# A change to a kernel

A Trainium2 kernel in raw Bass. Each change is traced through the code before it is run; then its result is given, and at the end why.

## The inputs

From the reference program:

~~~python
kernel_name = 'mk_seq_postln_d2_jaxref_r8_7fea7b'
~~~

The reference program's inputs, by name, type and shape:

~~~text
L0_attn_x: float32 [8, 256, 256]
L0_attn_in_proj_w: float32 [768, 256]
L0_attn_in_proj_b: float32 [768]
L0_attn_short_w: float32 [768, 1, 3]
L0_attn_short_b: float32 [768]
L0_attn_mlp_w0: float32 [64, 3]
L0_attn_mlp_b0: float32 [64]
L0_attn_sin_freq: float32 [1, 64]
L0_attn_mlp_w1: float32 [64, 64]
L0_attn_mlp_b1: float32 [64]
L0_attn_mlp_w2: float32 [64, 64]
L0_attn_mlp_b2: float32 [64]
L0_attn_mlp_w3: float32 [256, 64]
L0_attn_filter_bias: float32 [256]
L0_attn_out_proj_w: float32 [256, 256]
L0_attn_out_proj_b: float32 [256]
L0_ffn_W1: float32 [1024, 256]
L0_ffn_W2: float32 [256, 1024]
L0_ffn_W3: float32 [1024, 256]
L1_attn_Wq: float32 [256, 256]
L1_attn_Wk: float32 [256, 64]
L1_attn_Wv: float32 [256, 64]
L1_attn_Wo: float32 [256, 256]
L1_ffn_w_gate: float32 [256, 64]
L1_ffn_w_shared_up: float32 [256, 128]
L1_ffn_w_shared_down: float32 [64, 256]
L1_ffn_w_up: float32 [64, 256, 64]
L1_ffn_w_down: float32 [64, 32, 256]
~~~

## The kernel

This version passes the check below. Parts that the changes do not touch are left out, as marked.

~~~python
from contextlib import ExitStack
import concourse.bass as bass
from concourse import mybir
F32 = mybir.dt.float32
F32R = mybir.dt.float32r
BF16 = mybir.dt.bfloat16
U32 = mybir.dt.uint32
I32 = mybir.dt.int32
ALU = mybir.AluOpType
ACT = mybir.ActivationFunctionType
AX_X = mybir.AxisListType.X
P = 128
NB, L, D = 8, 256, 256
TOK = NB * L
LT = L // P
# ... lines 16 to 23 left out
E, EH, HS = 64, 32, 64
TOPK, CAP = 6, 128
EPT = P // EH
ET = E // EPT
# ... lines 28 to 41 left out
ROUNDS = 4
ROW_BANKS = (1, 3, 4, 7)
RTOK = TOK // ROUNDS
GROUPS = ET
XBUF, YBUF = 4, 3
DENSE = NB - 1
# ... lines 48 to 50 left out
def mixed_kernel(nc, x, xT, w_in, conv, mlp, w_out, b_out, w1, w3, w2, wqv, wo, wgate, ident_in, mats, decay, wexp,
                 out):
    with ExitStack() as ctx:
# ... lines 54 to 63 left out
        xtok = keep_sb("xtok", [P, NB * LT, D])
# ... lines 65 to 78 left out
        before = keep_sb("before", [P, E], BF16)
# ... lines 80 to 84 left out
        gshared = keep_sb("gshared", [HS, RTOK])
        vshared = keep_sb("vshared", [HS, RTOK])
# ... lines 87 to 90 left out
        dests_both = keep_sb("dests", [P, 2, LT, TOPK])
# ... lines 92 to 132 left out
        slot_int, own_int, dest_int = x3s[:, 0, 0:E].bitcast(I32), x3s[:, 0, E:2 * E].bitcast(I32), \
            x3s[:, 1, 0:LT * TOPK].bitcast(I32)
# ... lines 135 to 156 left out
        rs2 = sb("rs2", [P, LT, HQ + HKV])
        qpad = sb("qpad", [P, LT, G, HKV, 2, DH], F32R)
        kpad = sb("kpad", [P, LT, 2, HKV, 2, DH], F32R)
        identr = sb("identr", [P, P], F32R)
        vaug = sb("vaug", [P, LT, HKV, 32])
        QT = sb("QT", [P, G, L], F32R)
        KT = sb("KT", [P, 2, L], F32R)
        yT = sb("yT", [P, G, L])
        ynT = yT[:, 0:DT, :]
        rden = sb("rden", [P, LT, G, HKV])
        store_q = sb("store_q", [P, LT * G * P])
        sq, = views(store_q, (LT, QV))
        qn, kn = views(store_q, (LT, HQ * DH), (LT, HKV * DH))
        ytok, = views(store_q, (LT, HQ * DH))
        arg, turns, hf = lnC[0:FO, 0, :], lnC[0:FO, 1, :], lnC_in[0:FO, 0, :]
        layers_memory.close()
        def d_sb(name, shape, dt=F32):
            return keep_sb("mix_" + name, shape, dt)
        wex = d_sb("wex", [P, ET + 1, 3 * D])
        hshared = d_sb("hshared", [HS, TOK])
        gx = d_sb("gx", [P, XBUF, EPT, RW])
        gxT = d_sb("gxT", [P, 2, 2, 2 * D])
        gth = d_sb("gth", [P, 2, CAP])
        gh = d_sb("gh", [P, 2, CAP])
        gy = d_sb("gy", [P, YBUF, EPT, D])
        mine = d_sb("mine", [P, ET, EPT, TOPK])
        both = d_sb("both", [P, ET, EPT, 2, TOPK])
        gate_dest = d_sb("gate_dest", [P, ET, EPT, 2])
        where = d_sb("where", [P, ET, EPT], U32)
        parts = wex[:, 0:ET, :].rearrange("p (n t a) w -> p n t (a w)", n=4, t=LT)
        in_gx = gx.rearrange("p x e r -> p (x e r)")[:, 0:LT * TOPK * D].rearrange("p (t w) -> p t w", t=LT)
        in_gy = gy.rearrange("p y e d -> p (y e d)").rearrange("p (t w) -> p t w", t=LT)
        in_xT = x3T[:, :, 0:TOPK * D]
        back = [in_gx, in_gy, in_xT, parts[:, 0], parts[:, 1], parts[:, 2], parts[:, 3]]
        layers_end = d_sb("layers_end", [P, 320])
        dth = d_sb("dth", [P, 2, L])
        dh = d_sb("dh", [P, 2, L])
# ... lines 194 to 199 stand in the diff
        ps = ctx.enter_context(nc.psum_tensor("ps", [P, 8, 512], F32))
        bank = [ps[:, n, :] for n in range(8)]
        s_mat, s_filt, s_conv, s_u, s_wout, s_x, s_xT, s_w2l, s_wc = (sem("s_" + n) for n in (
            "mat", "filt", "conv", "u", "wout", "x", "xT", "w2l", "wc"))
        s_decay = sem("s_decay")
        s_wb = [sem("s_w1"), sem("s_w3")]
        s_zero, s_sent, s_wex = sem("s_zero"), sem("s_sent"), sem("s_wex")
        s_wexs = sem("s_wexs")
        s_gx = [sem(f"s_gx{n}") for n in range(XBUF)]
        s_gy = [sem(f"s_gy{n}") for n in range(YBUF)]
        s_back = [sem(f"s_back{n}") for n in range(DENSE)]
        s_out = [sem(f"s_out{n}") for n in range(2)]
        i_dve, i_pool, i_pe, i_act = (sem("i_" + n) for n in ("dve", "pool", "pe", "act"))
        i_w13hi, i_w13 = sem("i_w13hi"), sem("i_w13")
        i_w2 = sem("i_w2")
        i_w2pe = sem("i_w2pe")
        i_w2done = sem("i_w2done")
        i_bias2 = sem("i_bias2")
        i_zero = sem("i_zero")
        i_ids = sem("i_ids")
        i_pads = sem("i_pads")
        i_bout = sem("i_bout")
        names = """a_full a_proj a_free a_u a_conv a_vT a_vtok a_Vr a_Yr a_Yi a_yx a_ln a_x1hi a_x1T a_dve a_pool a_var
                   a_rstd a_kept a_Vi b_full b_free b_th b_g b_h b_ln b_x2T b_dve b_pool b_var b_rstd
                   b_kept c_qv c_sq c_ms c_rs c_q c_v c_qt c_qtc c_ktc c_s c_p c_pv c_y c_den c_ssum c_yn c_wo c_ss
                   c_rms c_wod c_tr c_x3 c_dve c_pool r_pool r_var r_rstd r_kept r_ln c_lg c_sc c_pick c_pos c_key
# ... lines 226 to 232 stand in the diff
                self.eng, self.s, self.per, self.n = eng, s, per, 0
            def begin(self, b):
                if self.n and self.per is None:
                    self.per = self.n
                self.b, self.n = b, 0
            def link(self, ins):
                self.n += 1
                ins.then_inc(self.s, 1)
            def settle(self):
                self.eng.wait_ge(self.s, self.n if self.per is None else self.b * self.per + self.n)
        def at(eng, name, b, k, per):
            eng.wait_ge(S[name], b * per + k)
        def ago(eng, name, b, k, per):
            if not (isinstance(b, int) and b == 0):
                eng.wait_ge(S[name], (b - 1) * per + k)
        def hold():
            nc.vector.memset(scratch[:, :], 0.0)
        def tiles(b):
            return bass.ds(b * LT, LT)
        def toks(b):
            return bass.ds(b * L, L)
        def halves(t):
            return t.rearrange("p (a n) -> p a n", a=2)
        ORDER = """R.ln1 A.u0 A.c0 B.up0 R.ln2 C.qv A.u1 A.c1 B.up1 R.tr A.u2 A.c2 R.logit B.up2 B.up3 C.q A.vT B.up4
                   B.up5 A.real C.qt A.imag S.send B.up6 C.s0 B.up7 C.s1 A.mix C.p0 C.s2 R.route B.down0 B.down1
                   A.back R.pos C.p1 R.slot A.out C.s3 C.p2 C.p3 A.ln1 A.ln2 B.down2 C.den B.down3 B.ln1 C.spread
                   B.ln2 A.tr R.copy C.out0 C.out1 C.square B.tr""".split()
        FIRST = """F.0 F.1 A.u0 A.u1 F.2 A.c0 A.c1 A.u2 F.3 F.8 A.vT F.12 A.c2 A.real F.4 F.5 A.imag A.Yr F.6 N.u0 N.u1
                   A.mix F.13 N.e0 N.c0 A.back N.e1 N.c1 F.14 A.out N.u2 A.ln1 F.15 A.ln2 F.7 A.tr N.e2""".split()
        SECOND = """F.10 A.vT B.up0 A.real B.up1 A.imag F.11 B.up2 B.up3 F.9 A.Yr B.up4 B.up5 A.mix B.up6 B.up7 A.c2
                    A.back B.down0 B.down1 A.out A.ln1 A.ln2 B.down2 B.down3 B.ln1 A.tr B.ln2 B.tr""".split()
        LAST_BUT_ONE = """R.ln1 B.up0 R.ln2 C.qv B.up1 R.tr B.up2 R.logit B.up3 S.send C.q B.up4 C.qt B.up5
                          B.up6 C.s0 C.s1 C.p0 C.s2 R.route B.up7 B.down0 B.down1 R.pos C.p1 R.slot R.copy C.s3
                          T.early C.p2 C.p3 C.den B.down2 B.down3 C.spread B.ln1 C.out0 C.out1 B.ln2 C.square
                          B.tr""".split()
        LAST = """R.ln1 C.qv R.ln2 S.rest C.nw C.q R.tr R.logit R.copy H.0 H.e0 R.route R.pos C.qt H.1 R.slot C.kt C.s0
                  H.d0 C.s1 T.send C.p0 C.s2 C.p1 K.0 C.s3 C.p2 H.e1 C.p3 H.d1 H.2 H.e2 C.den H.d2 K.1 C.spread C.out0
                  C.out1 C.square X.begin""".split()
        EXPERTS = """R.ln1 K.2 X.first R.ln2 X.1 R.tr R.logit X.2 R.route R.pos X.3 R.gates H.3""".split() + \
            [f"X.{n}" for n in range(LAG, GROUPS + LAG + 1)]
        def layers(eng, steps, after_first=None):
# ... lines 274 to 284 left out
            with eng.Fori(4, NB) as i:
                turn(i, i - 1, i - 2, i - 3, i - 4)
            turn(None, NB - 1, NB - 2, NB - 3, NB - 4, LAST_BUT_ONE)
            turn(None, None, NB - 1, NB - 2, NB - 3, LAST)
            turn(None, None, None, NB - 1, None, EXPERTS)
        def sent_before(eng, b):
            if not (isinstance(b, int) and b in (0, NB - 2)):
                eng.wait_ge(s_sent, b * 16 * LT * TOPK)
        def first_two_through(eng):
            at(eng, "a_kept", NB - 1, 1, 1)
            at(eng, "b_kept", NB - 1, 1, 1)
            at(eng, "b_x2T", NB - 1, 1, 1)
        def message_of(b):
            return (send_6, slots_6) if isinstance(b, int) and b == NB - 2 else (send, slots)
# ... lines 299 to 302 left out
        def at_last(b):
            return isinstance(b, int) and b == NB - 1
# ... lines 305 to 312 left out
        def _(sp):
# ... lines 314 to 319 left out
            sp.dma_start(xtok[:, :, :], x).then_inc(s_x, 16)
# ... lines 321 to 332 left out
            sp.dma_start(routed.rearrange("(p r) w -> p r w", p=P),
                         zero[:, 0:D].unsqueeze(1).broadcast_to([P, TOK * TOPK // P, D])).then_inc(s_zero, 16)
            first_two_through(sp)
            sp.dma_start(wex[:, ET, :], wexp[ET, :, 0:3 * D]).then_inc(s_wexs, 16)
            sp.dma_start(wex[:, 0:ET, :], wexp[0:ET, :, 0:3 * D].rearrange("j p w -> p j w")).then_inc(s_wex, 16)
            sp.wait_ge(s_sent, DENSE * 16 * LT * TOPK)
# ... lines 339 to 348 left out
            at(sp, "h_up", ROUNDS - 1, 1, 1)
            for b in range(DENSE):
                if b >= 3:
                    sp.wait_ge(S["q_dn"], 4 * (b - 2))
                rows = routed[b * L * TOPK:(b + 1) * L * TOPK, :].rearrange("(t p k) d -> p t (k d)", p=P, k=TOPK)
                sp.dma_start(back[b], rows).then_inc(s_back[b], 16)
            for n in range(2):
                sp.wait_ge(s_out[n], 16 * (NB // 2))
        @block.scalar
        def _(act):
# ... lines 359 to 376 left out
            def a_u(b, part):
# ... lines 378 to 380 left out
                for q in range(2):
                    m = 4 - 2 * part + q
                    nc.scalar.activation(u[:, m, 2:L + 2], columns[:, q, :], ACT.Identity,
                                         bias=bin_sb[:, m:m + 1])
                    last = nc.scalar.activation(uc[:, m, :], columns[:, q, :], ACT.Identity,
                                                bias=bias2[:, m:m + 1], scale=sw[:, 2, m:m + 1])
# ... lines 387 to 400 left out
            def b_th(b, h):
# ... lines 402 to 406 left out
                nc.scalar.activation(th[:, h % 2, :], bank[1 + h % 2][:, 0:L], ACT.Tanh, scale=0.5)\
# ... lines 408 to 412 left out
            def c_sq(b):
                at(act, "c_qv", b, 1, 1)
                ago(act, "c_ssum", b, 1, 1)
                for t in range(LT):
                    last = nc.scalar.activation(sq[:, t, :], bank[3 + t][:, 0:QV], ACT.Square, scale=DH ** -0.5)
# ... lines 418 to 440 left out
            def c_ss(b):
                at(act, "c_wo", b, 1, 1)
                at(act, "c_ms", b, 1, 1)
                for t in range(LT):
                    last = nc.scalar.activation(sq[:, t, 0:D], halves(bank[5])[:, t, :], ACT.Square,
                                                scale=D ** -0.5)
# ... lines 447 to 460 left out
            def c_sc(b):
                at(act, "c_lg", b, 1, 1)
                ago(act, "c_pick", b, 1, 1)
                nc.scalar.activation(rep[:, :, :], bank[5][:, 0:LT * E].rearrange("p (t e) -> p t e", t=LT),
                                     ACT.Tanh, scale=0.5).then_inc(S["c_sc"], 1)
            def h_act(r):
# ... lines 467 to 470 left out
                nc.scalar.activation(gshared[:, :], shared_bank(r)[0:HS, :], ACT.Tanh, scale=0.5).then_inc(S["h_th"], 1)
                nc.scalar.activation(vshared[:, :], shared_bank(r)[HS:2 * HS, :], ACT.Copy).then_inc(S["h_v"], 1)
            steps = {**{f"F.{k}": lambda _, k=k: f_sine(k) for k in range(3)}, "A.u0": lambda b: a_u(b, 0),
# ... lines 474 to 477 left out
                     **{f"H.e{r}": lambda _, r=r: h_act(r) for r in range(ROUNDS - 1)}, "H.3": lambda _: h_act(ROUNDS - 1),
# ... lines 479 to 490 left out
            def g_tanh(j):
# ... lines 492 to 494 left out
                nc.scalar.activation(gth[:, j % 2, :], bank[0][:, 0:CAP], ACT.Tanh, scale=0.5)\
                    .then_inc(S["g_th"], 1)
            def g_rows(j):
# ... lines 498 to 501 left out
                for i in (0, 1):
                    last = nc.scalar.activation(gy[:, j % YBUF, i, :], bank[ROW_BANKS[i]][:, 0:D], ACT.Copy,
                                                scale=gate_dest[:, j, i, 0:1])
                last.then_inc(S["g_ya"], 1)
            def q_tanh(k):
                act.wait_ge(S["q_up"], k + 1)
                if k >= 2:
                    act.wait_ge(S["q_g"], k - 1)
                nc.scalar.activation(dth[:, k % 2, :], bank[5][:, 0:L], ACT.Tanh, scale=0.5).then_inc(S["q_th"], 1)
            def q_widen(k):
                if k == 0:
                    at(act, "c_gates", 0, 1, 1)
                if k >= 2:
                    act.wait_ge(S["q_gt"], k - 1)
                nc.scalar.activation(wide[:, k % 2, :, :].rearrange("p t (e h) -> p t e h", e=EPT),
                                     kept[:, :, k * EPT:(k + 1) * EPT].unsqueeze(3).broadcast_to([P, LT, EPT, EH]),
                                     ACT.Copy).then_inc(S["q_wide"], 1)
            def x_begin():
                g_half(0, 0)
                g_half(0, 1)
            def x_step(n):
                if LAG <= n < GROUPS + LAG:
                    q_tanh(n - LAG)
                if n + 1 < GROUPS:
                    g_half(n + 1, 0)
                if n < GROUPS:
                    g_tanh(n)
                if 2 <= n <= GROUPS:
                    g_rows(n - 1)
                if n + 1 < GROUPS:
                    g_half(n + 1, 1)
                if LAG <= n < GROUPS + LAG - 1:
                    q_widen(n - LAG + 1)
            steps["R.gates"] = lambda _: q_widen(0)
            def x_first():
                g_tanh(0)
                g_half(1, 0)
                g_half(1, 1)
                g_rows(0)
            steps["X.begin"] = lambda _: x_begin()
            steps["X.first"] = lambda _: x_first()
# ... lines 543 to 548 stand in the diff
        def _(pe):
            mm, tr = nc.tensor.matmul, nc.tensor.transpose
            ident = ident_sb[:, :]
            def f_pe(k):
                if k == 0:
                    pe.wait_ge(s_filt, 16)
                    mm(bank[3][0:FO, 0:L], m0, pos_sb, start=True, stop=True).then_inc(i_pe, 1)
                elif k < 3:
                    pe.wait_ge(i_act, k)
                    mm(bank[3][0:FO, 0:L], (m1, m2)[k - 1], hf, start=True, stop=True).then_inc(i_pe, 1)
                elif k == 3:
                    pe.wait_ge(i_act, 3)
                    for t in range(LT):
                        last = mm(halves(bank[3])[:, t, :], hf[:, t * P:(t + 1) * P], m3, start=True, stop=True)
                    last.then_inc(i_pe, 1)
                else:
                    pe.wait_ge(i_dve, 20)
                    pe.wait_ge(s_mat, 32)
                    for q, (first, wide) in enumerate((("cos_t", "cos_w"), ("msin_t", "msin_w"))):
                        view = halves(bank[1 + q])
                        mm(view[:, 0, :], mat[first], taps[:, 0, :], start=True, stop=True)
                        mm(view[:, 1, :], mat[first], taps[:, 1, :], start=True, stop=False)
                        mm(view[:, 1, :], mat[wide], taps[:, 0, :], start=False, stop=True).then_inc(i_pe, 1)
            def hadamard():
                pe.wait_ge(i_w2, 6)
                at(pe, "a_u", 1, 3, 3)
                at(pe, "a_vtok", 1, 1, 1)
                for q in range(HT // 2):
                    mm(bank[4 + q][:, :], mat["had"], w2_tmp[:, 2 * q:2 * q + 2, :].rearrange("p a d -> p (a d)"),
                       start=True, stop=True).then_inc(i_w2pe, 1)
            def loaded():
                pe.wait_ge(i_w13, 4)
                pe.wait_ge(s_wc, 160)
                pe.wait_ge(s_xT, 16)
            def a_u(b, part):
                if at_first(b):
                    if part == 0:
                        pe.wait_ge(s_u, 32)
                elif at_second(b):
# ... lines 588 to 591 left out
                for q in range(2):
                    m = 4 - 2 * part + q
                    for c in range(DT):
                        last = mm(halves(a_bank(b, part))[:, q, :], win[:, c, m * P:(m + 1) * P], xT0[:, c, toks(b)],
# ... lines 596 to 603 left out
            def a_vT(b):
                if at_first(b):
                    at(pe, "a_u", 0, 1, 3)
                elif at_second(b):
# ... lines 608 to 613 left out
                for t in range(LT):
                    for m in range(DT):
                        last = tr(halves(a_bank(b, 3))[:, t, m * P:(m + 1) * P], vT[:, m, t * P:(t + 1) * P], ident)
                last.then_inc(S["a_full"], 1)
            def a_dft(b, k):
# ... lines 619 to 622 left out
                last = mm(bank[0][:, :], mat[("cos_t", "msin_t")[k]],
                          vtok[:, :, :].rearrange("p t d -> p (t d)"), start=True, stop=True)
                last.then_inc(S["a_full"], 1)
            def a_idft(b):
# ... lines 627 to 629 left out
                for m in range(DT):
                    for t in range(LT):
                        o = halves(bank[0])[:, m, t * P:(t + 1) * P]
                        mm(o, Yr[:, t, m * P:(m + 1) * P], mat["icos"], start=True, stop=False)
                        last = mm(o, Yi[:, t, m * P:(m + 1) * P], mat["imsin"], start=False, stop=True)
                last.then_inc(S["a_full"], 1)
            def a_out(b):
# ... lines 637 to 640 left out
                for t in range(LT):
                    for m in range(DT):
                        last = mm(halves(bank[0])[:, t, :], yx[:, m, t * P:(t + 1) * P], wout[:, m, :],
                                  start=m == 0, stop=m == DT - 1)
                last.then_inc(S["a_full"], 1)
            def turn_rows(dst, src, b, normed):
                for t in range(LT):
                    at(pe, normed, b, t + 1, 2)
                    for m in range(DT):
                        last = tr(halves(dst)[:, m, t * P:(t + 1) * P], src[:, t, m * P:(m + 1) * P], ident)
# ... lines 651 to 654 left out
            def b_up(b, h):
# ... lines 656 to 659 left out
                elif h == 0:
# ... lines 661 to 663 left out
                for q in range(2):
                    for n, (w, v) in enumerate(((w13hi, x1hi), (w13hi, x1lo), (w13lo, x1hi))):
                        for c in range(DT):
                            last = mm(halves(bank[1 + h % 2])[:, q, :], w[:, q, c, h * P:(h + 1) * P], v[:, c, :],
                                      start=c + n == 0, stop=c == DT - 1 and n == 2)
                last.then_inc(S["b_full"], 1)
            def b_down(b, part):
# ... lines 671 to 674 left out
                for h in hidden:
                    last = mm(halves(bank[1])[:, t, :], hT[:, h, t * P:(t + 1) * P], w2_sb[:, h, :],
# ... lines 677 to 684 left out
            def c_qv(b):
                at(pe, "b_x2T", b, 1, 1)
                ago(pe, "c_yn", b, 2, 2)
                for t in range(LT):
                    for c in range(DT):
                        last = mm(bank[3 + t][:, 0:QV], x2T[:, c, t * P:(t + 1) * P], wqv_sb[:, c, :],
                                  start=c == 0, stop=c == DT - 1)
                last.then_inc(S["c_qv"], 1)
            def c_qt(b):
                at(pe, "c_v", b, 1, 1)
                ago(pe, "c_sc", b, 1, 1)
                for t in range(LT):
                    at(pe, "c_q", b, t + 1, 2)
                    for g in range(G):
                        mm(halves(bank[5 + g // 2])[:, g % 2, t * P:(t + 1) * P],
                           qpad[:, t, g, :, :, :].rearrange("p h s d -> p (h s d)"), identr[:, :], start=True, stop=True)
                    for s in range(2):
                        last = mm(halves(bank[7])[:, s, t * P:(t + 1) * P],
# ... lines 703 to 705 left out
            def c_s(b, n):
# ... lines 707 to 712 left out
                for s in range(2):
                    for h in range(HKV):
                        r = slice(32 * h, 32 * h + 32)
                        last = mm(bank[3 + h][:, :], KT[r, s, t * P:(t + 1) * P],
# ... lines 717 to 720 left out
            def c_pv(b, n):
                if n == 2:
                    at(pe, "c_y", b, 1, 2)
                for i in range(4):
                    if i % 2 == 0:
                        at(pe, "c_p", b, 2 * n + 1 + i // 2, 8)
                    last = mm(bank[7][32 * i:32 * i + 32, :], vaug[:, n % 2, i, :], prob[n % 2][:, i, :],
                              start=n % 2 == 0, stop=n % 2 == 1, skip_group_check=True)
                last.then_inc(S["c_pv"], 1)
            def c_den(b):
                at(pe, "c_y", b, 2, 2)
                at(pe, "c_p", b, 8, 8)
                for t in range(LT):
                    for g in range(G):
                        last = tr(bank[3 + t][:, g * P:(g + 1) * P], yT[:, g, t * P:(t + 1) * P], ident)
                last.then_inc(S["c_den"], 1)
            def c_back(b):
                for t in range(LT):
                    at(pe, "c_yn", b, t + 1, 2)
                    for m in range(DT):
                        last = tr(halves(bank[6])[:, m, t * P:(t + 1) * P], ytok[:, t, m * P:(m + 1) * P], ident)
                last.then_inc(S["c_back"], 1)
            def c_wo(b, t):
                at(pe, "c_ynT", b, 1, 1)
                for m in range(DT):
                    last = mm(halves(bank[5])[:, t, :], ynT[:, m, t * P:(t + 1) * P], wo_sb[:, m, :],
# ... lines 747 to 752 left out
            def c_lg(b):
                at(pe, "c_x3", b, 1, 2)
                for t in range(LT):
                    for c in range(DT):
                        last = mm(bank[5][:, t * E:(t + 1) * E], x3s[:, c, t * P:(t + 1) * P], wg_sb[:, c, :],
                                  start=c == 0, stop=c == DT - 1)
                last.then_inc(S["c_lg"], 1)
            def c_pos(b):
                at(pe, "c_pick", b, 1, 1)
                there = bank[2]
                if isinstance(b, int) and b == DENSE:
                    there = bank[6]
                    at(pe, "k_add", ROUNDS - 2, 1, 2)
                if isinstance(b, int) and b >= NB - 2:
                    at(pe, "b_x2T", NB - 1, 1, 1)
# ... lines 768 to 773 left out
                mm(there[:, 0:E], trib[:, :], picked[:, 0, :], start=True, stop=False)
                mm(there[:, 0:E], onesb[:, :], before[:, :], start=False, stop=True)
                mm(there[:, E:2 * E], trib[:, :], picked[:, 1, :], start=True, stop=False)
                mm(there[:, E:2 * E], onesb[:, :], picked[:, 0, :], start=False, stop=False)
                mm(there[:, E:2 * E], onesb[:, :], before[:, :], start=False, stop=True).then_inc(S["c_pos"], 1)
            def h_pe(r):
# ... lines 780 to 783 left out
                if r == 2:
                    at(pe, "h_h", 0, 1, 1)
                    at(pe, "k_add", 0, 1, 2)
                elif r == 3:
                    at(pe, "c_key", DENSE, 1, 1)
                for c in range(DT):
                    last = mm(shared_bank(r)[:, :], wex[:, ET, c * P:(c + 1) * P], x3T[:, c, r * RTOK:(r + 1) * RTOK],
                              start=c == 0, stop=c == DT - 1)
                last.then_inc(S["h_up"], 1)
            def k_pe(r):
                at(pe, "h_h", r, 1, 1)
                if r == 0:
                    at(pe, "c_key", NB - 2, 1, 1)
                elif r == 1:
                    at(pe, "k_add", 0, 2, 2)
                else:
                    at(pe, "k_add", 1, 1, 2)
                for b in (2 * r, 2 * r + 1):
                    for t in range(LT):
                        n = b * LT + t
                        last = mm(halves(added_bank(b))[:, t, :], hshared[:, n * P:(n + 1) * P],
                                  wex[0:HS, ET, 2 * D:3 * D], start=True, stop=True)
                last.then_inc(S["k_mm"], 1)
            steps = {**{f"K.{n}": lambda _, n=n: k_pe(n) for n in range(ROUNDS - 1)},
# ... lines 808 to 810 left out
                     "A.real": lambda b: a_dft(b, 0), "A.imag": lambda b: a_dft(b, 1), "A.back": a_idft,
# ... lines 812 to 815 left out
                     "R.pos": c_pos, **{f"H.{r}": lambda _, r=r: h_pe(r) for r in range(ROUNDS)},
# ... lines 817 to 819 left out
            def g_turn(j, h):
                if h == 0:
                    pe.wait_ge(s_gx[j % XBUF], 16 * (j // XBUF + 1))
                if j == 0 and h == 0:
                    at(pe, "k_add", 1, 2, 2)
                else:
                    pe.wait_ge(S["g_x"], 2 * j + h)
                for i in (0, 1):
                    for c in range(DT):
                        last = tr(bank[2][:, (i * DT + c) * P:(i * DT + c + 1) * P],
                                  gx[:, j % XBUF, 2 * h + i, c * P:(c + 1) * P], ident)
                last.then_inc(S["g_tr"], 1)
            def g_up(j):
                if j == 0:
                    pe.wait_ge(s_wex, 16)
                    at(pe, "h_h", ROUNDS - 2, 1, 1)
# ... lines 836 to 838 left out
                for q in range(2):
                    for c in range(DT):
                        for i in range(EPT):
                            cols = slice(q * D + c * P + i * EH, q * D + c * P + (i + 1) * EH)
                            n = (i % 2 * DT + c) * CAP
                            last = mm(bank[0][i * EH:(i + 1) * EH, q * CAP:(q + 1) * CAP], wex[:, j, cols],
                                      gxT[:, j % 2, i // 2, n:n + CAP], start=c == 0, stop=c == DT - 1,
                                      skip_group_check=True)
                last.then_inc(S["g_up"], 1)
            def g_down(j):
                pe.wait_ge(S["g_h"], j + 1)
                if j == 0:
                    at(pe, "k_add", ROUNDS - 2, 2, 2)
# ... lines 852 to 854 left out
                for i in range(EPT):
                    k = slice(i * EH, (i + 1) * EH)
                    last = mm(bank[ROW_BANKS[i]][:, 0:D], gh[k, j % 2, :], wex[k, j, 2 * D:3 * D], start=True, stop=True)
                last.then_inc(S["g_dn"], 1)
            def q_up(k):
                if k == 0:
                    at(pe, "c_x3", DENSE, 2, 2)
                    at(pe, "c_sc", DENSE, 1, 1)
                else:
                    pe.wait_ge(S["q_v"], k)
                for q in range(2):
                    for c in range(DT):
                        last = mm(halves(bank[5])[:, q, :], wex[:, k, q * D + c * P:q * D + (c + 1) * P],
                                  x3T[:, c, DENSE * L:(DENSE + 1) * L], start=c == 0, stop=c == DT - 1)
                last.then_inc(S["q_up"], 1)
            def q_gates(k):
# ... lines 871 to 874 left out
                for t in range(LT):
                    last = tr(bank[0][:, D + t * P:D + (t + 1) * P], wide[:, k % 2, t, :], ident)
                last.then_inc(S["q_gt"], 1)
            def q_down(k):
                if k == 0:
                    at(pe, "h_h", ROUNDS - 1, 1, 1)
                    for t in range(LT):
                        n = DENSE * LT + t
                        mm(halves(bank[6])[:, t, :], hshared[:, n * P:(n + 1) * P], wex[0:HS, ET, 2 * D:3 * D],
                           start=t == 0, stop=False, skip_group_check=True)
                pe.wait_ge(S["q_h"], k + 1)
                for t in range(LT):
                    last = mm(halves(bank[6])[:, t, :], dh[:, k % 2, t * P:(t + 1) * P], wex[:, k, 2 * D:3 * D],
                              start=False, stop=k == ET - 1, skip_group_check=True)
                last.then_inc(S["q_dn"], 1)
            def x_begin():
                g_turn(0, 0)
                g_turn(0, 1)
            def x_step(n):
                if LAG <= n < GROUPS + LAG:
                    q_up(n - LAG)
                if n + 1 < GROUPS:
                    g_turn(n + 1, 0)
                if LAG <= n < GROUPS + LAG:
                    q_gates(n - LAG)
                if n < GROUPS:
                    g_up(n)
                if 2 <= n <= GROUPS:
                    g_down(n - 1)
                if n + 1 < GROUPS:
                    g_turn(n + 1, 1)
                if n > LAG:
                    q_down(n - LAG - 1)
            def x_first():
                g_up(0)
                g_turn(1, 0)
                g_turn(1, 1)
                g_down(0)
            steps["X.begin"] = lambda _: x_begin()
            steps["X.first"] = lambda _: x_first()
# ... lines 915 to 934 stand in the diff
            setup = Chain(dve, i_dve)
            setup.begin(0)
            dve.wait_ge(s_conv, 16)
            V.memset(u[:, :, 0:2], 0.0).then_inc(i_bias2, 1)
            V.tensor_tensor(bias2[:, :], bin_sb, sw[:, 2, :], ALU.mult).then_inc(i_bias2, 1)
            dve.wait_ge(i_bias2, 2)
            V.tensor_tensor(bias2[:, :], bias2[:, :], sbias, ALU.add).then_inc(i_bias2, 1)
            dve.wait_ge(s_filt, 16)
            def f_argument(k):
                dve.wait_ge(i_pe, k + 1)
                setup.link(V.tensor_scalar(arg, bank[3][0:FO, 0:L], mb[:, k:k + 1], mb[:, 3:4], ALU.add, ALU.mult))
                setup.settle()
                setup.link(V.tensor_scalar(turns, arg, 1.0 / TWO_PI, ROUND, ALU.mult, ALU.add))
                setup.settle()
                setup.link(V.tensor_scalar(turns, turns, ROUND, None, ALU.subtract))
                setup.settle()
                for part in (TWO_PI_HI, TWO_PI_LO):
                    setup.link(V.scalar_tensor_tensor(out=arg, in0=turns, scalar=-part, in1=arg,
                                                      op0=ALU.mult, op1=ALU.add))
                    setup.settle()
                setup.link(V.tensor_scalar(arg, arg, PI_SAFE, -PI_SAFE, ALU.min, ALU.max))
            def f_taps():
                dve.wait_ge(i_pe, 4)
                dve.wait_ge(s_decay, 16)
                setup.link(V.tensor_tensor(taps[:, :, :], halves(bank[3]), decay_sb[:, :, :], ALU.mult))
                setup.settle()
                setup.link(V.tensor_tensor(taps[0:1, 0, :], taps[0:1, 0, :], fb, ALU.add))
            def f_spectra():
                dve.wait_ge(i_pe, 5)
                setup.link(V.tensor_copy(Kr[:, :, :], halves(bank[1])))
                dve.wait_ge(i_pe, 6)
                setup.link(V.tensor_copy(Ki[:, :, :], halves(bank[2])))
                setup.settle()
            f_steps = {"F.0": lambda _: f_argument(0), "F.1": lambda _: f_argument(1), "F.2": lambda _: f_argument(2),
                       "F.3": lambda _: f_taps(), "F.4": lambda _: f_spectra()}
            def w13_rest(q, c):
                dve.wait_ge(i_w13hi, q + 1)
                V.tensor_tensor(w13lo[:, q, c, :], w13raw[:, q, c, :], w13hi[:, q, c, :].bitcast(F32), ALU.subtract)\
# ... lines 973 to 1046 left out
            def a_ln(b):
# ... lines 1048 to 1050 left out
                V.tensor_tensor(lnA_in[:, :, :], halves(bank[0]), xtok[:, tiles(b), :],
# ... lines 1052 to 1073 left out
            def b_ln(b):
                at(dve, "b_full", b, 9, 10)
                at(dve, "a_kept", b, 1, 1)
                V.tensor_tensor(lnB_in[:, :, :], halves(bank[1]), xtok[:, tiles(b), :], ALU.add)\
# ... lines 1078 to 1157 left out
            def r_ln(b):
# ... lines 1159 to 1162 left out
                for t in range(LT):
                    row = xtok[:, bass.ds(b * LT + t, 1), :].rearrange("p o d -> p (o d)")
# ... lines 1165 to 1173 left out
            def r_ln2(b):
                ago(dve, "c_tr", b, 1, 1)
                ago(dve, "r_kept", b, 1, 1)
                ago(dve, "c_copy", b, 1, 1)
                norm("R", b, lnC_in, lnC)
            def c_route(b):
# ... lines 1180 to 1187 left out
                ch.link(V.tensor_reduce(tsum[:, :], top[:, :, 0:TOPK], AX_X, ALU.add))
                ch.link(V.memset(top[:, :, TOPK:8], -1.0))
# ... lines 1190 to 1201 left out
            def c_slots(b):
# ... lines 1203 to 1206 left out
                last_batch = isinstance(b, int) and b == DENSE
# ... lines 1208 to 1226 left out
            def r_message(b):
# ... lines 1228 to 1243 left out
                for t in range(LT):
                    for k in range(TOPK):
                        n = t * TOPK + k
# ... lines 1247 to 1253 left out
            def h_dve(r):
# ... lines 1255 to 1258 left out
                h = hshared[:, r * RTOK:(r + 1) * RTOK]
                V.scalar_tensor_tensor(out=gshared[:, :], in0=gshared[:, :], scalar=1.0, in1=shared_bank(r)[0:HS, :],
# ... lines 1261 to 1264 left out
            def k_dve(r):
                at(dve, "k_mm", r, 1, 1)
                for b in (2 * r, 2 * r + 1):
                    at(dve, "r_kept", b, 1, 1)
                    V.tensor_tensor(xtok[:, tiles(b), :], halves(added_bank(b)), xtok[:, tiles(b), :], ALU.add)\
                        .then_inc(S["k_add"], 1)
            steps = {**{f"K.{n}": lambda _, n=n: k_dve(n) for n in range(ROUNDS - 1)},
                     **f_steps, "A.c0": lambda b: a_conv(b, 0), "A.c1": lambda b: a_conv(b, 1),
                     "A.c2": lambda b: a_conv(b, 2), "A.imag": lambda b: None if isinstance(b, int) and b < 2 else a_Yr(b), "A.Yr": a_Yr, "A.mix": a_Yi, "A.back": a_yx, "A.ln1": a_ln, "A.ln2": a_ln2,
# ... lines 1274 to 1276 left out
                     **{f"H.d{r}": lambda _, r=r: h_dve(r) for r in range(ROUNDS - 1)}, "H.3": lambda _: h_dve(ROUNDS - 1),
# ... lines 1278 to 1280 left out
            def g_meta(j):
                dve.wait_ge(s_gx[j % XBUF], 16 * (j // XBUF + 1))
                row = gx[:, j % XBUF, :, :]
                V.tensor_tensor(mine[:, j, :, :], row[:, :, CODE:CODE + TOPK], own[:, j * EPT:(j + 1) * EPT].unsqueeze(2)
                                .broadcast_to([P, EPT, TOPK]), ALU.is_equal).then_inc(S["g_mt"], 1)
                dve.wait_ge(S["g_mt"], 4 * j + 1)
                V.tensor_tensor(both[:, j, :, :, :], row[:, :, GATE:RW].rearrange("p e (q k) -> p e q k", q=2),
                                mine[:, j, :, :].unsqueeze(2).broadcast_to([P, EPT, 2, TOPK]), ALU.mult)\
# ... lines 1289 to 1316 left out
                V.scalar_tensor_tensor(out=h, in0=dth[:, k % 2, :], scalar=1.0, in1=bank[5][:, 0:L],
                                       op0=ALU.add, op1=ALU.mult).then_inc(S["q_g"], 1)
                dve.wait_ge(S["q_g"], k + 1)
                V.tensor_tensor(h, h, bank[5][:, L:2 * L], ALU.mult).then_inc(S["q_v"], 1)
            def q_gate(k):
                dve.wait_ge(S["q_gt"], k + 1)
                dve.wait_ge(S["q_v"], k + 1)
                h = dh[:, k % 2, :]
                V.tensor_tensor(h, h, bank[0][:, D:D + L], ALU.mult).then_inc(S["q_h"], 1)
            def x_step(n):
                dense = LAG <= n < GROUPS + LAG
                if dense:
                    q_hidden(n - LAG)
                if n + 1 < GROUPS:
                    g_meta(n + 1)
                if n < GROUPS:
                    g_hidden(n)
                if dense:
                    q_gate(n - LAG)
                if 2 <= n <= GROUPS:
                    g_rows(n - 1)
            def x_first():
                g_hidden(0)
                g_meta(1)
                g_rows(0)
            steps["X.begin"] = lambda _: g_meta(0)
            steps["X.first"] = lambda _: x_first()
            steps.update({f"X.{n}": lambda _, n=n: x_step(n) for n in range(GROUPS + LAG + 1)})
            steps.update({step: lambda _, n=n: w2_across(n) for n, step in enumerate(("F.8", "F.10", "F.11"))})
            layers(dve, steps)
            def e_sum(s):
                if s >= 2:
                    at(dve, "e_ln", s - 2, LT, LT)
                total = lnE_in[:, s % 2, :, :]
                if s == 0:
                    dve.wait_ge(S["q_dn"], ET)
                    at(dve, "r_kept", DENSE, 1, 1)
                    V.tensor_tensor(total, halves(bank[6]), xtok[:, tiles(DENSE), :], ALU.add)\
# ... lines 1355 to 1370 stand in the diff
                last.then_inc(S["e_acc"], 1)
                at(dve, "e_acc", s, 2, 2)
                hold()
# ... lines 1374 to 1392 stand in the diff
            Gp = nc.gpsimd
            Gp.memset(onesb[:, :], 1.0)
            Gp.memset(before[:, :], 0.0)
            Gp.memset(mhalf[:, :], -0.5)
            Gp.memset(rms_eps[:, :], RMS_EPS)
            Gp.memset(ln_eps[:, :], LN_EPS)
            Gp.memset(send[:, LT - 1, :], 0.0).then_inc(i_zero, 1)
            Gp.memset(dests_step[:, :, :], float(L * TOPK))
            Gp.iota(slot_int[:, :], pattern=[[-CAP, E]], base=NSLOT, channel_multiplier=0)
            Gp.iota(own_int[:, :], pattern=[[-CAP, E]], base=NSLOT, channel_multiplier=-1)
            Gp.iota(dest_int[:, :], pattern=[[P * TOPK, LT], [1, TOPK]], base=-L * TOPK - NOWHERE,
                    channel_multiplier=TOPK).then_inc(i_ids, 1)
            pool.wait_ge(i_ids, 1)
            Gp.tensor_copy(slot_base[:, :], slot_int[:, :])
            Gp.tensor_copy(own[:, :], own_int[:, :])
            Gp.tensor_copy(dests[:, :, :].rearrange("p t k -> p (t k)"), dest_int[:, :]).then_inc(i_ids, 1)
            Gp.memset(kpad[:, :, :, :, :, :].bitcast(F32), 0.0)
            Gp.memset(vaug[:, :, :, :], 0.0).then_inc(i_pool, 1)
            pool.wait_ge(i_pool, 1)
            Gp.memset(vaug[:, :, :, DH:DH + 1], 1.0)
            pool.wait_ge(s_mat, 32)
            Gp.tensor_copy(identr[:, :], ident_sb[:, :])
            Gp.tensor_copy(trib[:, :], mat["tri"]).then_inc(i_pads, 1)
            def with_bias(some):
                pool.wait_ge(s_x, 32)
                for t in some:
                    last = Gp.tensor_tensor(out=xtok[:, t, :], in0=xtok[:, t, :], in1=bout[:, :], op=ALU.add)
                last.then_inc(i_bout, 1)
            def rstd_of(key, b):
                k = key.lower()
                at(pool, k + "_var", b, 1, 1)
                ago(pool, k + "_ln", b, 2, 2)
                Gp.tensor_tensor(out=rstd[key][:, :], in0=mv[key][:, :, 1], in1=ln_eps[:, :], op=ALU.add)\
                    .then_inc(S[k + "_pool"], 1)
                at(pool, k + "_pool", b, 1, 1)
                Gp.tensor_tensor(out=rstd[key][:, :], in0=rstd[key][:, :], in1=mhalf[:, 0:LT], op=ALU.pow)\
                    .then_inc(S[k + "_rstd"], 1)
            def keep(key, b, src):
                k = key.lower()
                at(pool, k + "_ln", b, 2, 2)
                Gp.tensor_copy(xtok[:, tiles(b), :], src[:, :, :]).then_inc(S[k + "_kept"], 1)
# ... lines 1434 to 1458 left out
            def c_before(b):
                if isinstance(b, int) and b == DENSE:
# ... lines 1461 to 1467 left out
            def r_send(b, first=0, end=LT * TOPK):
                row, to = message_of(b)
                if first == 0:
# ... lines 1471 to 1473 left out
                    goes = row[:, :, DEST:DEST + TOPK]
# ... lines 1475 to 1479 left out
                for n in range(first, end):
                    t, k = n // TOPK, n % TOPK
# ... lines 1482 to 1485 left out
            def g_scatter(j):
# ... lines 1487 to 1489 left out
                for i in range(EPT):
                    Gp.indirect_dma_start(
                        out=routed, out_offset=bass.IndirectOffsetOnAxis(ap=where[:, j, i:i + 1], axis=0),
                        in_=gy[:, j % YBUF, i, :], in_offset=None, bounds_check=TOK * TOPK - 1, oob_is_err=False)\
# ... lines 1494 to 1502 left out
            steps["F.7"] = lambda _: with_bias(range(2 * LT, NB * LT))
            layers(pool, steps)
            def e_half(b):
                pool.wait_ge(s_back[b], 16)
                if b >= 2:
                    pool.wait_ge(S["e_acc"], 2 * b - 1)
                k = TOPK // 2
                rows = [back[b][:, :, n * D:(n + 1) * D] for n in range(k, TOPK)]
                Gp.tensor_tensor(out=half[:, b % 2, :, :], in0=rows[0], in1=rows[1], op=ALU.add)\
                    .then_inc(S["e_p"], 1)
                at(pool, "e_p", b, 1, 1)
                Gp.tensor_tensor(out=half[:, b % 2, :, :], in0=half[:, b % 2, :, :], in1=rows[2], op=ALU.add)\
                    .then_inc(S["e_half"], 1)
            def e_power(b):
                at(pool, "e_var", b, 1, 1)
                Gp.tensor_tensor(out=rstdE[:, b % 2, :], in0=mvE[:, b % 2, :, 1], in1=ln_eps[:, :], op=ALU.add)\
                    .then_inc(S["e_pow"], 1)
                at(pool, "e_pow", b, 1, 1)
                Gp.tensor_tensor(out=rstdE[:, b % 2, :], in0=rstdE[:, b % 2, :], in1=mhalf[:, 0:LT], op=ALU.pow)\
                    .then_inc(S["e_rstd"], 1)
            e_power(0)
            for b in range(DENSE):
                e_half(b)
                if b:
                    e_power(b)
            e_power(NB - 1)
def kernel(**inputs):
# ... lines 1530 to 1542 left out
    wexp = np.zeros((ET + 1, P, EW), up.dtype)
    for q, part in enumerate((up[:, :, :EH], up[:, :, EH:])):
        a = part.reshape(ET, EPT, DT, P, EH).transpose(0, 3, 2, 1, 4)
        wexp[:ET, :, q * D:(q + 1) * D] = a.reshape(ET, P, D)
    wexp[:ET, :, 2 * D:3 * D] = v["L1_ffn_w_down"].reshape(ET, P, D)
    wexp[:ET, :, 3 * D:] = n[None, :, None] % E == EPT * np.arange(ET)[:, None, None] + n[None, None, :] // EH
    shared = v["L1_ffn_w_shared_up"].reshape(DT, P, 2, HS)
    for c in range(DT):
        for q in range(2):
            wexp[ET, :, c * P + q * HS:c * P + (q + 1) * HS] = shared[c, :, 1 - q]
    wexp[ET, :HS, 2 * D:3 * D] = v["L1_ffn_w_shared_down"]
# ... lines 1554 to 1607 left out
    return r.results[0]["out_0"].reshape(NB, L, D)
~~~

## The check

Each version is built for the chip and then run in the instruction-level simulator with its race detector on. The run must end, and the outputs must be finite and agree with the reference within bounds. A version can fail by a data race, a semaphore race, a deadlock, NaN or inf, wrong values, a read of memory that it has not written, or a refusal by the build. The simulator fills memory that was never written with NaN and refuses most reads of bytes that still belong to an earlier tile.

## Change 1, to the kernel above

~~~diff
--- before.py
+++ after.py
@@ -194,6 +194,7 @@
         wide = d_sb("wide", [P, 2, LT, P])
         half = d_sb("half", [P, 2, LT, D])
         lnE, lnE_in = d_sb("lnE", [P, 2, LT, D]), d_sb("lnE_in", [P, 2, LT, D])
+        shiftE = d_sb("shiftE", [P, 2, LT])
         statE, mvE, rstdE = d_sb("statE", [P, 2, LT, 6]), d_sb("mvE", [P, 2, LT, 2]), d_sb("rstdE", [P, 2, LT])
         xdisp = nc.dram_tensor("xdisp", (NSLOT, RW), F32, kind="Internal").ap()
         routed = nc.dram_tensor("routed", (TOK * TOPK, D), F32, kind="Internal").ap()
@@ -226,7 +227,7 @@
                    c_slot c_copy c_ids c_before c_cnt r_dve c_rden c_back c_ynT
                    g_mt h_up h_th h_v h_g h_h g_tr g_x g_up g_th g_g g_h g_dn g_ya g_yb
                    k_mm k_add c_gates q_wide q_up q_gt q_th q_g q_v q_h q_dn
-                   e_pe e_half e_p e_sum e_acc e_var e_pow e_rstd e_ln""".split()
+                   e_pe e_half e_p e_shift e_acc e_var e_pow e_rstd e_ln""".split()
         S = {n: sem(n) for n in names}
         class Chain:
             def __init__(self, eng, s, per=None):
@@ -543,6 +544,14 @@
             steps.update({f"X.{n}": lambda _, n=n: x_step(n) for n in range(GROUPS + LAG + 1)})
             layers(act, steps)
             for s, b in enumerate((DENSE, *range(DENSE))):
+                if s < NB - 1:
+                    at(act, "e_shift", s, 1, 1)
+                    if s >= 2:
+                        act.wait_ge(s_out[s % 2], 16 * (s // 2))
+                    for t in range(LT):
+                        nc.scalar.activation(lnE[:, s % 2, t, :], lnE_in[:, s % 2, t, :], ACT.Identity,
+                                             bias=shiftE[:, s % 2, t:t + 1], scale=rstdE[:, s % 2, t:t + 1])\
+                            .then_inc(S["e_ln"], 1)
                 at(act, "e_ln", s, LT, LT)
                 act.dma_start(out[:, b * LT:(b + 1) * LT, :], lnE[:, s % 2, :, :]).then_inc(s_out[s % 2], 16)
         @block.tensor
@@ -915,20 +924,24 @@
             steps.update({f"X.{n}": lambda _, n=n: x_step(n) for n in range(GROUPS + LAG + 1)})
             steps["F.9"] = lambda _: hadamard()
             layers(pe, steps, loaded)
+            at(pe, "r_kept", DENSE, 1, 1)
+            at(pe, "k_add", ROUNDS - 2, 2, 2)
             for b in range(DENSE):
-                for t in range(LT):
-                    n = b * LT + t
-                    if n >= 4:
-                        pe.wait_ge(S["e_sum"], n - 3)
-                    sums = bank[n % 4][:, 0:D]
-                    if b == DENSE - 1:
-                        mm(sums, hshared[:, n * P:(n + 1) * P], wex[0:HS, ET, 2 * D:3 * D], start=True, stop=False)
-                    if t == 0:
-                        pe.wait_ge(s_back[b], 16)
-                    for k in range(TOPK // 2):
-                        last = mm(sums, ident, back[b][:, t, k * D:(k + 1) * D],
-                                  start=k == 0 and b < DENSE - 1, stop=k == TOPK // 2 - 1)
-                    last.then_inc(S["e_pe"], 1)
+                if b == 0:
+                    pe.wait_ge(s_back[b], 16)
+                elif b >= 4:
+                    at(pe, "e_acc", b - 3, 1, 2)
+                mm(bank[b % 4][:, :], ident, xtok[:, tiles(b), :], start=True, stop=False, skip_group_check=True)
+                if b == DENSE - 1:
+                    for t in range(LT):
+                        n = b * LT + t
+                        mm(halves(bank[b % 4])[:, t, :], hshared[:, n * P:(n + 1) * P], wex[0:HS, ET, 2 * D:3 * D],
+                           start=False, stop=False, skip_group_check=True)
+                pe.wait_ge(s_back[b], 16)
+                for k in range(TOPK // 2):
+                    last = mm(bank[b % 4][:, :], ident, back[b][:, :, k * D:(k + 1) * D], start=False,
+                              stop=k == TOPK // 2 - 1, skip_group_check=True)
+                last.then_inc(S["e_pe"], 1)
         @block.vector
         def _(dve):
             V = nc.vector
@@ -1355,16 +1368,9 @@
                         .then_inc(S["e_acc"], 1)
                 else:
                     b = s - 1
-                    if b == 0:
-                        at(dve, "k_add", ROUNDS - 2, 2, 2)
-                    for t in range(LT):
-                        n = b * LT + t
-                        dve.wait_ge(S["e_pe"], n + 1)
-                        V.tensor_tensor(lnE_in[:, s % 2, t, :], bank[n % 4][:, 0:D], xtok[:, n, :], ALU.add)\
-                            .then_inc(S["e_sum"], 1)
-                    dve.wait_ge(S["e_sum"], (b + 1) * LT)
                     at(dve, "e_half", b, 1, 1)
-                    V.tensor_tensor(total, total, half[:, b % 2, :, :], ALU.add).then_inc(S["e_acc"], 1)
+                    at(dve, "e_pe", b, 1, 1)
+                    V.tensor_tensor(total, halves(bank[b % 4]), half[:, b % 2, :, :], ALU.add).then_inc(S["e_acc"], 1)
                 at(dve, "e_acc", s, 1, 2)
                 for t in range(LT):
                     last = V.bn_stats(statE[:, s % 2, t, :], lnE_in[:, s % 2, t, :])
@@ -1374,19 +1380,23 @@
                 for t in range(LT):
                     last = V.bn_aggr(mvE[:, s % 2, t, :], statE[:, s % 2, t, :])
                 last.then_inc(S["e_var"], 1)
+            def e_shift(s):
+                at(dve, "e_rstd", s, 1, 1)
+                V.scalar_tensor_tensor(out=shiftE[:, s % 2, :], in0=mvE[:, s % 2, :, 0], scalar=-1.0,
+                                       in1=rstdE[:, s % 2, :], op0=ALU.mult, op1=ALU.mult).then_inc(S["e_shift"], 1)
             def e_norm(s):
                 at(dve, "e_rstd", s, 1, 1)
-                if s >= 2:
-                    dve.wait_ge(s_out[s % 2], 16 * (s // 2))
+                at(dve, "e_ln", s - 1, LT, LT)
+                dve.wait_ge(s_out[s % 2], 16 * (s // 2))
                 for t in range(LT):
                     V.tensor_scalar(lnE[:, s % 2, t, :], lnE_in[:, s % 2, t, :], mvE[:, s % 2, t, 0:1],
                                     rstdE[:, s % 2, t:t + 1], ALU.subtract, ALU.mult).then_inc(S["e_ln"], 1)
             e_sum(0)
-            e_norm(0)
+            e_shift(0)
             for s in range(1, NB):
                 e_sum(s)
                 if s > 1:
-                    e_norm(s - 1)
+                    e_shift(s - 1)
             e_norm(NB - 1)
         @block.gpsimd
         def _(pool):
~~~

### Trace

1. Hunks in order.
 - Allocation: new `shiftE` [P,2,LT] fp32, 16 bytes per partition, placed before `statE, mvE, rstdE`.
 - Names: `e_sum` becomes `e_shift`, so the semaphore count is unchanged.
 - ACT tail: for s = 0..6 ACT normalises into `lnE` with scale `rstdE` and bias `shiftE`, and increments `e_ln`.
 - PE tail: one [P,512] group per batch in `bank[b % 4]`, now including `xtok`. `e_pe` counts once per batch.
 - DVE `e_sum`: one add of `halves(bank[b % 4])` and `half`.
 - DVE: new `e_shift`, while `e_norm` runs only for s = 7 with an added `e_ln` wait.

2. Does the sum keep all its terms? Batch b below 6 gets x by identity (`start=True`) and `back[b]` columns k = 0, 1, 2 from PE. `half` gives k = 3, 4, 5. The shared part for b = 0..5 is already in `xtok` through `k_dve` rounds 0..2. Batch 6 adds `hshared[:, n * P:(n + 1) * P]` for n = 12, 13. Batch 7 stays on bank 6 in the s = 0 arm. Every term appears once.

3. Do the accumulate flags hold? The only `start=True` covers all 512 columns of the bank. The Trainium skill's PSUM page says it clears the bits of the 2 KiB bank, overwrites and sets them. Every later matmul, including the two half-bank ones at b = 6, has `start=False` and adds. No second group opens in the bank before the DVE read. The output is 512 fp32 words, which is exactly one bank.

4. Are the operands legal? `ident`, `xtok` and `back` are all fp32. The moving operand `back[b][:, :, k * D:(k + 1) * D]` is [P,2,256] with an outer step of 1536 against a flat 512-column output. Is a two-dimensional free pattern against a flat output accepted? `c_s` writes `bank[3 + h][:, :]`, but its moving operand line is left out. `QT` is [P, G, L], and 512 columns are likely two of its groups of L = 256, which lie one after another, so the form may not be the same. The element counts agree: 2 × 256 = 512. Partitions come from dim 0 in all cases. No printed line refuses it, though a small doubt remains.

5. Who writes `xtok` last? Batches 0..5: DVE in `k_dve`, six `k_add` increments. `at(pe, "k_add", ROUNDS - 2, 2, 2)` is 2*2+2 = 6. Batch 6: Pool `keep`; `at(pe, "r_kept", DENSE, 1, 1)` is 8. Both stand before the loop, so all PE reads are ordered after the writes. The DVE `k_add` wait goes away together with its `xtok` reads of batches 0..6; batch 7 keeps its `r_kept` wait.

6. Are the banks free, now that columns 256:512 are written too?
 - Bank 0 upper half holds `q_gates` output, read by DVE `q_gate`. `q_down(15)` on PE waits `q_h` >= 16, the increment of that last read, and precedes the tail in PE order.
 - Bank 0 lower half: `g_down(15)` waits `g_h` >= 16.
 - Banks 1 and 3 are read by ACT `g_rows(15)`, and bank 2 by the copy counted on `g_x`. The b = 0 trip waits `s_back[0]` before any tail matmul. The SP waits before that load are partly left out (339 to 348), but a load of `routed` needs the last scatter, which needs the last `gy` rows. ACT issues its bank 2 copy for group 15 before those rows.
 - Older uses by shared rounds: `q_down(0)` waited `h_h` for round 3, and `k_add` = 6 covers the added banks.

7. Bank reuse, b >= 4: b = 4 waits `at(pe, "e_acc", 1, 1, 2)` = 3. `e_acc` runs 1, 2 for s = 0, then 3 on the total add of s = 1, which reads bank 0 for batch 0. b = 5 waits 5 (s = 2, bank 1), and b = 6 waits 7 (s = 3, bank 2). Each is exactly the reader of that bank. PE writes and DVE reads of one bank never overlap, since `at(dve, "e_pe", b, 1, 1)` is b+1 and each batch gives one increment on its last matmul.

8. DVE `e_sum(s)`: one PSUM input, one SBUF input, both [P,2,256]. `half[b % 2]` is rewritten by Pool for b >= 2 after `e_acc` >= 2b-1. b = 2 needs 3, the s = 1 add that read slot 0. b = 6 needs 11, the s = 5 add for batch 4. These agree.

9. `e_shift(s)` reads `mvE` and `rstdE` after `e_rstd` >= s+1; Pool increments that only after `e_var`. The result is (mean * -1) * rstd. ACT computes rstd*x + shift = (x - mean)*rstd, matching the old form. ACT waits `e_shift` >= s+1, which follows the DVE waits on `e_acc` and `e_rstd`, so `lnE_in`, `rstdE` and `shiftE` are all complete before its read. The ACT scale and bias are [P,1] fp32 operands; the Trainium skill's ScalarE page allows both as pointers.

10. Can DVE or Pool overwrite a slot that ACT still reads? DVE order is sum0, shift0, sum1, sum2, shift1, sum3, shift2, ..., sum7, shift6, norm7. sum2 waits `e_ln` >= 2 before writing `lnE_in[0]`. shift2 follows sum3's wait for 4, so `shiftE[0]` from s = 0 is free. shift6 follows sum7's wait for `e_ln` >= 12, past s = 4. For `rstdE`, `e_power(2)` needs `e_var` >= 3, which comes after sum2's `e_ln` wait. `mvE[0]` is rewritten by sum2 after `e_ln` >= 2, hence after shift0.

11. `lnE` slots: ACT at s = 2 waits `s_out[0]` >= 16, the s = 0 store; s = 6 waits 48, for stores 0, 2, 4. `e_norm(7)` waits `s_out[1]` >= 48, for stores 1, 3, 5. ACT waits its own `e_ln` before each store, so the DMA sees finished rows.

12. `e_ln` now has two incrementing engines. ACT makes 14 increments. DVE waits `at(dve, "e_ln", 6, 2, 2)` = 14 before its two, so no earlier threshold can be met by DVE. ACT's final wait for 16 takes the DVE pair.

13. Cycles? sum2 needs ACT norm 0, which needs shift0, already issued. sum3 needs norm 1, and shift1 is issued after sum2. sum7 needs norm 5, and shift5 is issued after sum6. PE b = 4 needs the s = 1 add, which needs `e_pe` 1 and `e_half` 1. norm7 needs ACT norm 6, which needs shift6, issued just before. Stores need nothing further. No cycle forms.

14. Leftovers: printed lines contain no remaining `S["e_sum"]`. The new tensor is 16 bytes, and the three small tensors after it shift. `shiftE` is written only in the tail, after the layers' work. The total space cannot be formed from the printed lines.

15. Weighing: no fault was found. The riskiest new access is the full write of bank 0 over the gates half, closed by `pe.wait_ge(S["q_h"], k + 1)` in `q_down(15)`. Next is the shared `e_ln` count, closed by `at(dve, "e_ln", s - 1, LT, LT)`. What remains is a build doubt over the strided moving operand. The forecast is a pass.

Verdict before the run: it passes the check (chance of passing: 88 in 100).

### Result

The version passed the check. It also gave the right result on a Trainium2 chip.

## Why change 1 passed

A near version failed with a semaphore race:

~~~text
SemaphoreRace: Activation (I-1143) waits for semaphore $255 e_ln >= 14, which can be met by Activation (I-1140) (incremented it to 13), Activation (I-1141) (incremented it to 14) and also by DVE (I-5532) (incremented it to 15), DVE (I-5533) (incremented it to 16): on hardware the wait may pass after either.
~~~

From that version to this one:

~~~diff
--- before.py
+++ after.py
@@ -1387,4 +1387,5 @@
             def e_norm(s):
                 at(dve, "e_rstd", s, 1, 1)
+                at(dve, "e_ln", s - 1, LT, LT)
                 dve.wait_ge(s_out[s % 2], 16 * (s // 2))
                 for t in range(LT):
~~~

The place that the near run tests is `e_ln`, which now has two incrementing engines. ACT adds 1 per row tile for s = 0..6, 14 in all. DVE adds the last two in `e_norm(NB - 1)`. ACT waits `at(act, "e_ln", s, LT, LT)` before each store, and for s = 6 that wait is for 14.

The near version lacks `at(dve, "e_ln", s - 1, LT, LT)` in `e_norm`. Its last earlier `e_ln` wait on DVE is in `e_sum(7)`, `at(dve, "e_ln", s - 2, LT, LT)`, for 12. Nothing then orders the DVE increments after ACT's 13th and 14th. The message says so: the wait for 14 can be met by Activation I-1140 and I-1141, and also by DVE I-5532 and I-5533. If the DVE increments came first, ACT could start the s = 6 store from `lnE[:, 0]` before its own two rows were complete.

With the line, DVE waits for `e_ln` >= 6*2+2 = 14 before it increments to 15 and 16. Only ACT's increments can then meet the wait for 14, and the wait for 16 needs both DVE increments. The rule, that a wait must not be one that two different sets of increments can meet, comes from the message.

The trace in hindsight. The forecast was right. Step 12 decided it: it recounts to 14 ACT increments, a DVE wait for 14, then two more up to 16. Step 15 ranked bank 0 first and the `e_ln` count second; the near run shows that the count fails without its line, while no run shown tests bank 0. One detail of step 4 is false: the outer step of 1536 does not hold for `back[2]`, which is `x3T[:, :, 0:TOPK * D]`. The printed code indexes `x3T` up to column (DENSE + 1) * L = 2048, so its outer step is at least 2048. The slip does not change the verdict, because the operand is still [P, 2, 256] with a strided outer dim. Step 4 left a doubt, with the operand line of `c_s` left out; the passing build settles that the strided moving operand is accepted. Step 6 rested partly on left-out SP waits before the `back` loads; the pass reports no race there in the simulator, and the right result on the chip agrees. Step 14 could not form the space total; the build accepted it.

To carry over. When a change moves part of a semaphore's increments to another engine, check for each wait that every increment of the second engine that the wait does not count is ordered after the wait or after the increments that it counts, the last handover included.
